# A change to a kernel

A Trainium2 kernel in raw Bass. Each change is traced through the code before it is run; then its result is given, and at the end why.

## The inputs

From the reference program:

~~~python
kernel_name = 'mk_xattn_ffn_d4_seqx_r8_e30cd0'
~~~

The reference program's inputs, by name, type and shape:

~~~text
x: float32 [4, 256, 128]
ctx_1024: float32 [4, 1601, 128]
mask_SxS2_fk1: float32 [256, 1601]
mask_1x1xSxS2_ik0: int32 [1, 1, 256, 1601]
L0_xattn_Wq: float32 [128, 128]
L0_xattn_bq: float32 [128]
L0_xattn_Wk: float32 [128, 128]
L0_xattn_bk: float32 [128]
L0_xattn_Wv: float32 [128, 128]
L0_xattn_bv: float32 [128]
L0_xattn_Wo: float32 [128, 128]
L0_xattn_bo: float32 [128]
L0_ffn_w_gate: float32 [512, 128]
L0_ffn_w_up: float32 [512, 128]
L0_ffn_w_down: float32 [128, 512]
L1_xattn_Wk: float32 [128, 128]
L1_xattn_Wv: float32 [128, 128]
L1_xattn_bv: float32 [128]
L1_xattn_Wq: float32 [128, 128]
L1_xattn_bq: float32 [128]
L1_xattn_Wo: float32 [128, 128]
L1_xattn_bo: float32 [128]
L1_ffn_ln1_w: float32 [128]
L1_ffn_ln1_b: float32 [128]
L1_ffn_w_qkv: float32 [128, 384]
L1_ffn_w_proj: float32 [128, 128]
L1_ffn_ln2_w: float32 [128]
L1_ffn_ln2_b: float32 [128]
L1_ffn_gate_w: float32 [128, 8]
L1_ffn_gate_b: float32 [8]
L1_ffn_w1: float32 [8, 128, 512]
L1_ffn_w2: float32 [8, 512, 128]
L2_xattn_w_q: float32 [128, 1024]
L2_xattn_w_k: float32 [128, 1024]
L2_xattn_w_v: float32 [128, 1024]
L2_xattn_w_o: float32 [1024, 128]
L2_ffn_clip_x: float32 [1]
L2_ffn_clip_down: float32 [1]
L2_ffn_w_gate: float32 [352, 128]
L2_ffn_w_up: float32 [352, 128]
L2_ffn_w_down: float32 [128, 352]
L3_xattn_Wq: float32 [128, 128]
L3_xattn_bq: float32 [128]
L3_xattn_Wk: float32 [128, 128]
L3_xattn_bk: float32 [128]
L3_xattn_Wv: float32 [128, 128]
L3_xattn_bv: float32 [128]
L3_xattn_Wo: float32 [128, 128]
L3_xattn_bo: float32 [128]
L3_ffn_U1: float32 [128, 32]
L3_ffn_V1: float32 [32, 512]
L3_ffn_b1: float32 [512]
L3_ffn_U2: float32 [512, 32]
L3_ffn_V2: float32 [32, 128]
L3_ffn_b2: float32 [128]
~~~

## The kernel

This version passes the check below. Parts that the changes do not touch are left out, as marked.

~~~python
from contextlib import ExitStack
import numpy as np
import concourse.bass as bass
from concourse import mybir
F32 = mybir.dt.float32
BF16 = mybir.dt.bfloat16
I32 = mybir.dt.int32
ALU = mybir.AluOpType
ACT = mybir.ActivationFunctionType
X = mybir.AxisListType.X
P = 128
D = 128
B, S, SC = 4, 256, 1601
TT = B * S // P
KT = (SC + P - 1) // P
SCP = KT * P
HEADS = 16
ROUND = 12582912.0
LOWEST = -3.0e38
# ... lines 20 to 24 left out
EXPERTS, HID = 8, 512
# ... lines 26 to 29 left out
def pipelined(eng, total, unroll, lag, step, peel=1):
# ... lines 31 to 39 left out
class Link:
    def __init__(self, eng, sem, per_step=0):
        self.eng, self.sem, self.per_step = eng, sem, per_step
        self.base, self.n = 0, 0
    def at(self, t):
# ... lines 45 to 49 left out
class Core:
    def __init__(self, nc, ctx, inp):
        self.nc, self.ctx, self.inp = nc, ctx, inp
# ... lines 53 to 55 left out
        self.xnT = self.sb(ctx, "xnT", [P, B * S], F32)
        self.ctxT = self.sb(ctx, "ctxT", [P, B, SCP], F32)
        self.ident = self.sb(ctx, "ident", [P, P], F32)
# ... lines 59 to 61 left out
        self.bank = [ctx.enter_context(nc.psum_tensor(f"bank{i}", [P, 512], F32)) for i in range(4)]
        self.wide = [ctx.enter_context(nc.psum_tensor(f"wide{i}", [P, 1024], F32)) for i in range(2)]
        self.bank += [w[:, 512 * i:512 * (i + 1)] for w in self.wide for i in range(2)]
    def sb(self, ctx, name, shape, dt):
        return ctx.enter_context(self.nc.sbuf_tensor(name, shape, dt))
    def sem(self, name):
        self.sems.append(self.nc.alloc_semaphore(name=name))
        return self.sems[-1]
# ... lines 70 to 73 left out
def start_stage(core):
    nc = core.nc
    loaded, made = core.sem("start_loaded"), core.sem("start_made")
    with nc.Block() as block:
        @block.sync
        def _(sp):
            sp.dma_start(core.x[:, :, :], core.inp["x"].rearrange("(t p) d -> p t d", p=P)).then_inc(loaded, 16)
            sp.dma_start(core.ident[:, :], core.inp["ident"]).then_inc(loaded, 16)
            sp.wait_ge(loaded, 16 * 2)
        @block.vector
        def _(dve):
            dve.memset(core.ones[:, :], 1.0)
            dve.memset(core.eps[:, :], LN_EPS)
            dve.wait_ge(loaded, 16 * 2)
            dve.tensor_copy(core.identb[:, :], core.ident[:, :]).then_inc(made, 1)
            dve.wait_ge(made, 1)
def layernorm_stage(core, name, src, dst, dstT=None, affine=None, loads=()):
# ... lines 91 to 101 left out
        block = ctx.enter_context(nc.Block())
        @block.sync
        def _(sp):
            n = 0
            if affine:
                for i in range(2):
                    sp.dma_start(wb[:, i, :], affine[i].partition_broadcast(P)).then_inc(affine_in, 16)
            for tile, dram in loads:
                sp.dma_start(tile, dram).then_inc(loaded, 16)
                n += 1
            if n:
                sp.wait_ge(loaded, 16 * n)
        @block.scalar
        def _(act):
            act.wait_ge(dev_ready, 1)
            act.activation(std[:, :], var[:, :], ACT.Sqrt).then_inc(dev_done, 1)
            if dstT is not None:
                act.wait_ge(turned, 1)
                act.activation(dstT[:, 0:512], core.bank[0][:, :], ACT.Copy).then_inc(copied, 1)
        @block.tensor
        def _(pe):
            if dstT is not None:
                for t in range(TT):
                    pe.wait_ge(normed, t + 1)
                    ins = pe.transpose(core.bank[t // 4][:, (t % 4) * P:(t % 4 + 1) * P], dst[:, t, :], core.ident[:, :])
                    if t % 4 == 3:
                        ins.then_inc(turned, 1)
# ... lines 129 to 159 left out
def split_project_stage(core, name, w, bias, scale, from_ctx, k_parts, q_stack, v_rows, clear, late_loads):
    nc = core.nc
    cols = SCP if from_ctx else B * S
# ... lines 163 to 175 left out
    cleared, late = core.sem(name + "_cleared"), core.sem(name + "_late")
    k_stored = [core.sem(f"{name}_k_stored{i}") for i in range(2)]
    v_stored = [core.sem(f"{name}_v_stored{i}") for i in range(2)]
    with ExitStack() as ctx:
# ... lines 180 to 185 left out
        block = ctx.enter_context(nc.Block())
        kbank, vbank, qbank = core.bank[0:2], core.bank[2:4], core.bank[4:6]
        @block.sync
        def _(sp):
            if from_ctx:
                def load(v, k):
                    if isinstance(v, int) and 2 * v + k >= nb:
                        return
                    if not isinstance(v, int) or v > 0:
                        sp.wait_ge(v_ready, ng * (2 * v + k - 1))
                    sp.dma_start(ctxb[:, k, :], core.inp["ctxT"][:, 2 * v + k, :]).then_inc(ctx_in[k], 16)
                pipelined(sp, nb, 2, 0, load)
            for tile, dram in late_loads:
                sp.dma_start(tile, dram).then_inc(late, 16)
            if late_loads:
                sp.wait_ge(late, 16 * len(late_loads))
# ... lines 202 to 225 left out
        def _(pe):
# ... lines 227 to 229 left out
            def step(v, k):
                b = 2 * v + k
                first = isinstance(v, int) and b == 0
                src = ctxb[:, k, :] if from_ctx else core.xnT[:, :]
# ... lines 234 to 252 left out
        def _(act):
# ... lines 254 to 257 left out
            def step(v, k):
# ... lines 259 to 262 left out
                for c in range(n_ck):
                    act.wait_ge(k_ready, n_ck * b + c + 1)
                    act.activation(kf[:, k, c * ck:(c + 1) * ck], kbank[c % 2][:, 0:ck], ACT.Identity,
                                   bias=bias[:, 1:2]).then_inc(k_evac, 1)
# ... lines 267 to 277 left out
        def _(dve):
# ... lines 279 to 289 left out
            def step(v, k):
# ... lines 291 to 294 left out
                for g, (kt, m) in enumerate(groups):
# ... lines 296 to 299 left out
                    src = vbank[g % 2][:, 0:m * P].rearrange("p (t h d) -> p t h d", t=m, h=HEADS)
# ... lines 301 to 310 left out
def attention_stage(core, name, acc, wo, heads, dh, nk, load_operands, dmas, load_values, scores_rhs, lhs, vtile, mask):
# ... lines 312 to 314 left out
    UN = 8
    RING = UN // 2
    EXP, TURN, RECIP, PV, OUT, ACC = 1, 3, 3, 4, 5, 6
# ... lines 318 to 331 left out
    with ExitStack() as ctx:
        sc = core.sb(ctx, name + "_sc", [P, 4, nk], F32)
        pr = core.sb(ctx, name + "_pr", [P, 4, kts * P], F32)
        prT = core.sb(ctx, name + "_prT", [P, 2, kts, P], F32)
        mx = core.sb(ctx, name + "_mx", [P, 2, nch], F32)
        nmx = core.sb(ctx, name + "_nmx", [P, 4], F32)
        tot = core.sb(ctx, name + "_tot", [P, 4], F32)
        rtot = core.sb(ctx, name + "_rtot", [P, 4], F32)
        u_sb = core.sb(ctx, name + "_u", [P, 2, P], F32)
        block = ctx.enter_context(nc.Block())
# ... lines 342 to 345 left out
        def place(u):
            return (u // heads, u % heads) if heads > 1 else (u, 0)
# ... lines 348 to 351 left out
        def _(sp):
            def step(v, k):
                u = RING * v + k
                if not isinstance(v, int) or v > 0:
                    sp.wait_ge(scores_ready, nch * (2 * u - 6))
                load_operands(sp, *place(u), k, loaded[k])
                if not isinstance(v, int) or v > 0:
                    sp.wait_ge(pv_done, 2 * u - 6)
                load_values(sp, *place(u), k, v_loaded[k])
            pipelined(sp, units, RING, 0, step)
        @block.tensor
        def _(pe):
            def score_chunk(v, k, c):
# ... lines 365 to 370 left out
                at, w = chunks[c]
                pe.matmul(s_bank[c][:, 0:w], lhs(k // 2, k % 2), scores_rhs(k // 2, b, at, w),
                          start=True, stop=True).then_inc(scores_ready, 1)
            def turn_group(v, k, g):
                t = UN * v + k - TURN
                kt, m = groups[g]
                bank, before = turns(v, k, g)
# ... lines 378 to 386 left out
            def value_group(v, k, g):
                t, c = UN * v + k - PV, (k - PV) // 2
                bank, before = turns(v, k - PV + TURN, g)
# ... lines 390 to 419 left out
        def copy_group(eng, copy, v, k, g):
            t = UN * v + k - TURN
            kt, m = groups[g]
# ... lines 423 to 429 left out
        def _(act):
            copy = lambda out, src: act.activation(out, src, ACT.Copy)
            def step(v, k):
                if live(v, k, TURN):
                    copy_group(act, copy, v, k, 0)
                if live(v, k, EXP):
                    t = UN * v + k - EXP
                    slot = (k - EXP) % 4
# ... lines 438 to 441 left out
                    act.activation(pr[:, slot, 0:nk], sc[:, slot, :], ACT.Exp, bias=nmx[:, slot:slot + 1],
                                   scale=1.0, accum_out=tot[:, slot:slot + 1]).then_inc(exp_done, 1)
# ... lines 444 to 448 left out
        def _(dve):
# ... lines 450 to 453 left out
            def maxima(v, k, cs):
                t = UN * v + k
                for c in cs:
                    at, w = chunks[c]
# ... lines 458 to 463 left out
            def step(v, k):
                if live(v, k, ACC):
# ... lines 466 to 471 left out
                    slot = (k - ACC) % 4
# ... lines 473 to 486 left out
                if live(v, k, RECIP):
                    slot = (k - RECIP) % 4
# ... lines 489 to 491 left out
def turned_attention_stage(core, name, acc, wo, nk, ring, share, lags, load_operands, dmas, load_values, ks, qs, qx, vs, mask,
                           maskT):
    nc = core.nc
    ROWS, EXP, PV, OUT, ACC = lags
# ... lines 496 to 513 left out
     u_out, wo_done, recip_done, acc_done, setup, passed) = (core.sem(f"{name}_{s}") for s in names)
# ... lines 515 to 519 left out
    with ExitStack() as ctx:
        junk = core.sb(ctx, name + "_junk", [P, 2, nk], F32) if mask else None
        prT = core.sb(ctx, name + "_prT", [P, 2, kts, S], F32)
        mx = core.sb(ctx, name + "_mx", [P, 2, 2, npc // 2], F32) if mask else None
        nmx = core.sb(ctx, name + "_nmx", [P, 2, 2], F32)
# ... lines 525 to 527 left out
        rtot = core.sb(ctx, name + "_rtot", [P, 2, 2], F32)
        u_sb = core.sb(ctx, name + "_u", [P, 2, S], F32)
        block = ctx.enter_context(nc.Block())
# ... lines 531 to 534 left out
        def place(v, k, lag):
            u = ring * v + k - lag
            if share == 1:
                return u // HEADS, u % HEADS
            return (k - lag) % B, ring // B * v + (k - lag) // B
        @block.sync
        def _(sp):
            def step(v, k):
                u = ring * v + share * k
                if not isinstance(v, int) or v > 0:
                    sp.wait_ge(turned_ready, ng * (u - ring + share))
                load_operands(sp, *place(v, share * k, 0), k, loaded[k])
                if not isinstance(v, int) or v > 0:
                    sp.wait_ge(pv_done, u - ring + share)
                load_values(sp, *place(v, share * k, 0), k, v_loaded[k])
            pipelined(sp, units // share, ring // share, 0, step)
        @block.tensor
        def _(pe):
# ... lines 553 to 566 left out
            def turned_group(v, k, g):
                u, c = ring * v + k - EXP, (k - EXP) % ring
                bank = core.wide[(ng * (k - EXP) + g) % 2]
                kt, m = groups[g]
# ... lines 571 to 574 left out
                for j in range(m):
                    at, keys = (kt + j) * P, min(P, nk - (kt + j) * P)
# ... lines 577 to 581 left out
            def value_group(v, k, g):
                u, c = ring * v + k - PV, (k - PV) % ring
                kt, m = groups[g]
# ... lines 585 to 655 left out
        def _(pool):
            def step(v, k):
                u, c = ring * v + k, k % 2
                chain = lambda ins, n: (ins.then_inc(cut, 1), pool.wait_ge(cut, 3 * u + n))
                pool.wait_ge(max_ready, u + 1)
                if not first(v, k, 0, 2):
                    pool.wait_ge(rows_ready, u - 1)
                chain(pool.tensor_tensor(parts[:, c, :, 0], nmx[:, c, :], zero[:, :], ALU.add), 1)
                chain(pool.tensor_tensor(rest[:, :], nmx[:, c, :], parts[:, c, :, 0], ALU.subtract), 2)
                chain(pool.tensor_tensor(parts[:, c, :, 1], rest[:, :], zero[:, :], ALU.add), 3)
                pool.tensor_tensor(parts[:, c, :, 2], rest[:, :], parts[:, c, :, 1], ALU.subtract).then_inc(cut_done, 1)
            pool.memset(zero[:, :], 0.0).then_inc(setup, 1)
            pool.wait_ge(setup, 1 + nu)
            pipelined(pool, units, ring, 0, step)
        @block.vector
        def _(dve):
# ... lines 672 to 697 left out
            def add_up(v, k):
                u, slot = ring * v + k - ACC, (k - ACC) % 2
# ... lines 700 to 719 left out
def bias_stage(core, name, acc, bv, wo_t, bo):
    nc = core.nc
    spread, mixed, added = core.sem(name + "_spread"), core.sem(name + "_mixed"), core.sem(name + "_added")
# ... lines 723 to 725 left out
        block = ctx.enter_context(nc.Block())
        @block.tensor
        def _(pe):
            pe.wait_ge(spread, 1)
            pe.matmul(core.bank[0][:, 0:D], bvb[:, :], wo_t, start=True, stop=True).then_inc(mixed, 1)
        @block.vector
        def _(dve):
            dve.tensor_scalar(bvb[:, :], core.ones[:, :], bv, None, ALU.mult).then_inc(spread, 1)
            dve.wait_ge(mixed, 1)
            dve.tensor_tensor(row[:, :], core.bank[0][:, 0:D], bo, ALU.add).then_inc(added, 1)
            dve.wait_ge(added, 1)
            dve.tensor_tensor(acc[:, :, :], acc[:, :, :], row[:, :].unsqueeze(1).broadcast_to([P, TT, D]),
                              ALU.add).then_inc(added, 1)
            dve.wait_ge(added, 2)
def wide_project_stage(core, name, heads, dh, wq_blocks, wk_blocks, bq, scale, wv, qk_parts, v_rows):
# ... lines 741 to 743 left out
    width = heads * dh
# ... lines 745 to 752 left out
    with ExitStack() as ctx:
# ... lines 754 to 759 left out
        block = ctx.enter_context(nc.Block())
# ... lines 761 to 767 left out
        def _(sp):
            def load_weights(v, k):
                m = 2 * v + k
                if not isinstance(v, int) or v > 0:
                    sp.wait_ge(qk_ready, 2 * per * (m - 1))
                sp.dma_start(wqb[:, k, :], wq_blocks[m]).then_inc(w_in[k], 16)
                sp.dma_start(wkb[:, k, :, :], wk_blocks[m]).then_inc(w_in[k], 16)
            over_blocks(sp, load_weights)
            def load_ctx(v, k):
                b = 2 * v + k
                if not isinstance(v, int) or v > 0:
                    sp.wait_ge(v_ready, KT * nh * (b - 1))
                sp.dma_start(ctxb[:, k, :], core.inp["ctxT"][:, b, :]).then_inc(ctx_in[k], 16)
            pipelined(sp, B, 2, 0, load_ctx)
        @block.gpsimd
        def _(pool):
# ... lines 784 to 795 left out
            for k in range(2):
                pool.wait_ge(v_stored[k], 16 * B // 2)
        @block.tensor
        def _(pe):
# ... lines 800 to 818 left out
            def values(v, k):
                b = 2 * v + k
                first = isinstance(v, int) and b == 0
                pe.wait_ge(ctx_in[k], 16 * (v + 1))
                for kt in range(KT):
                    for c, (at, w) in enumerate(halves):
                        n = kt * nh + c
                        if not (first and n < 2):
                            pe.wait_ge(v_evac, KT * nh * b + n - 1)
                        pe.matmul(vbank[(KT * nh * k + n) % 2][:, 0:w], ctxb[:, k, kt * P:(kt + 1) * P],
                                  wv[:, at:at + w], start=True, stop=True).then_inc(v_ready, 1)
            pipelined(pe, B, 2, 0, values)
        @block.scalar
        def _(act):
            def queries(v, k):
                m = 2 * v + k
                if not isinstance(v, int) or v > 0:
                    act.wait_ge(qk_stored[k], 16 * v)
                for j in range(per):
                    for c in range(2):
                        act.wait_ge(qk_ready, 2 * per * m + 2 * j + c + 1)
                        act.activation(qk[:, k, j, c * 512:(c + 1) * 512], qkbank[c][:, :], ACT.Copy).then_inc(qk_evac, 1)
            over_blocks(act, queries)
        @block.vector
        def _(dve):
            def queries(v, k):
# ... lines 845 to 847 left out
                for c in range(2):
                    dve.wait_ge(q_ready, 2 * m + c + 1)
                    dve.tensor_scalar(qb[:, k, c * 512:(c + 1) * 512], qbank[c][:, :], bq, scale,
                                      ALU.add, ALU.mult).then_inc(q_evac, 1)
            over_blocks(dve, queries)
            def values(v, k):
                b = 2 * v + k
                if not isinstance(v, int) or v > 0:
                    dve.wait_ge(v_stored[k], 16 * v)
                for kt in range(KT):
                    for c, (at, w) in enumerate(halves):
                        n = kt * nh + c
                        dve.wait_ge(v_ready, KT * nh * b + n + 1)
                        dve.tensor_copy(vb[:, k, at // dh:(at + w) // dh, kt * dh:(kt + 1) * dh],
                                        vbank[(KT * nh * k + n) % 2][:, 0:w].rearrange("p (h d) -> p h d", d=dh)
                                        ).then_inc(v_evac, 1)
            pipelined(dve, B, 2, 0, values)
def ffn0_stage(core, w):
# ... lines 866 to 869 left out
    (sums_ready, x_quantized, x_turned, x_ready, gu_ready, silu_done, h_quantized, h_turned, h_ready, down_ready,
     added) = (core.sem("ffn0_" + s) for s in names)
    with ExitStack() as ctx:
# ... lines 873 to 876 left out
        wq = core.sb(ctx, "ffn0_wq", [P, 3, FF0], BF16)
# ... lines 878 to 890 left out
        block = ctx.enter_context(nc.Block())
# ... lines 892 to 898 left out
        def _(pe):
# ... lines 900 to 906 left out
            def step(v, k):
                t = 2 * v + k
                if live(v, k, 0):
# ... lines 910 to 912 left out
                    pe.matmul(u_bank[k][:, :], xqT[:, bass.ts(t, P)], wq[:, 1, :], start=True, stop=True).then_inc(gu_ready, 1)
                if live(v, k, 1):
# ... lines 915 to 922 left out
                    if not early(v, k, 1, 2):
                        pe.wait_ge(added, t - 2)
# ... lines 925 to 930 left out
        def _(act):
            act.wait_ge(x_turned, 1)
            act.activation(xqT[:, 0:512], tb[0][:, 0:512], ACT.Copy).then_inc(x_ready, 1)
            act.wait_ge(fc, 3)
            def step(v, k):
                t = 2 * v + k
                if live(v, k, 0):
# ... lines 938 to 940 left out
                    act.activation(gs[:, k, :], g_bank[k][:, :], ACT.Silu, scale=fgu[:, 0, bass.ts(t, 1)]).then_inc(silu_done, 1)
                if live(v, k, 1):
# ... lines 943 to 946 left out
                    act.activation(hT[:, j, :], tb[j][:, 0:FF0], ACT.Copy).then_inc(h_ready, 1)
            pipelined(act, TT, 2, 1, step, peel=2)
        @block.vector
        def _(dve):
# ... lines 951 to 976 left out
            def step(v, k):
                t = 2 * v + k
                if live(v, k, 0):
# ... lines 980 to 986 left out
                    if not early(v, k, 0, 2):
                        dve.wait_ge(added, t - 1)
# ... lines 989 to 994 left out
                if live(v, k, 1):
# ... lines 996 to 998 left out
                    dve.scalar_tensor_tensor(tile, d_bank[j][:, 0:D], hf[:, j:j + 1], tile, ALU.mult, ALU.add).then_inc(added, 1)
            pipelined(dve, TT, 2, 1, step, peel=2)
def moe_stage(core, y, zT, w1, w2, gw, gb, rank):
# ... lines 1002 to 1004 left out
    logits_ready, up_ready, gelu_done, down_ready, added = (core.sem("moe_" + s) for s in names)
    w_in = [core.sem(f"moe_w_in{i}") for i in range(2)]
    steps = 2 * EXPERTS
    with ExitStack() as ctx:
# ... lines 1009 to 1014 left out
        block = ctx.enter_context(nc.Block())
# ... lines 1016 to 1021 left out
        def _(sp):
            def step(v, k):
                e = 2 * v + k
                if not isinstance(v, int) or v > 0:
                    sp.wait_ge(down_ready, 2 * (e - 1))
                sp.dma_start(w1b[:, k, :], w1[e]).then_inc(w_in[k], 16)
                sp.dma_start(w2b[:, k, :, :], w2[e]).then_inc(w_in[k], 16)
            pipelined(sp, EXPERTS, 2, 0, step)
        @block.tensor
        def _(pe):
# ... lines 1032 to 1035 left out
            def step(v, k):
# ... lines 1037 to 1045 left out
                if live(v, k, 1):
                    j = (k - 1) % 4
                    pe.wait_ge(gelu_done, 4 * i)
                    if not early(v, k, 1, 2):
                        pe.wait_ge(added, 4 * (i - 2))
# ... lines 1051 to 1057 left out
        def _(act):
            def step(v, k):
                i = 4 * v + k
                for c in range(4):
                    act.wait_ge(up_ready, 4 * i + c + 1)
                    if c == 0 and not early(v, k, 0, 2):
                        act.wait_ge(down_ready, i - 1)
                    act.activation(hid[:, k % 2, c, :], up_bank[c][:, :], ACT.Gelu_apprx_tanh).then_inc(gelu_done, 1)
            pipelined(act, steps, 4, 0, step)
        @block.vector
        def _(dve):
            link = Link(dve, gc)
            wide = lambda a: a.unsqueeze(1).broadcast_to([P, TT, EXPERTS])
# ... lines 1071 to 1079 left out
            def step(v, k):
                if live(v, k, 1):
# ... lines 1082 to 1085 left out
                    for q in range(4):
                        t = 4 * (j % 2) + q
                        tile = y[:, t, :]
                        if not early(v, k, 1, 2):
                            dve.wait_ge(added, 4 * (i - 3) + q + 1)
                        dve.scalar_tensor_tensor(tile, down_bank[j % 2][:, q * D:(q + 1) * D], lg[:, t, bass.ts(e, 1)],
                                                 tile, ALU.mult, ALU.add).then_inc(added, 1)
            pipelined(dve, steps, 4, 1, step)
            dve.wait_ge(added, 4 * steps)
            link(dve.tensor_tensor(core.x[:, :, :], core.x[:, :, :], y[:, :, :], ALU.add))
def ffn2_stage(core, w_gu, w_down, clips):
# ... lines 1097 to 1099 left out
    (chain, w_quantized, w_turned, w_ready, col_ready, col_turned, top_ready, top_spread, exp_done, gu_ready,
     silu_done, gu_read, down_ready, scaled, out_turned, w_copied, xq_ready) = (core.sem("ffn2_" + s) for s in names)
# ... lines 1102 to 1104 left out
    with ExitStack() as ctx:
        sb = lambda n, shape, dt: core.sb(ctx, "ffn2_" + n, shape, dt)
# ... lines 1107 to 1126 left out
        block = ctx.enter_context(nc.Block())
        bank = core.bank
# ... lines 1129 to 1134 left out
        def _(pe):
# ... lines 1136 to 1141 left out
            for r in range(2):
                pe.wait_ge(col_ready, r + 1)
                pe.transpose(bank[7][0:1, 0:P], col[:, :], core.ident[:, :]).then_inc(col_turned, 1)
# ... lines 1145 to 1163 left out
            for c in range(2):
                pe.wait_ge(scaled, c + 1)
# ... lines 1166 to 1170 left out
        def _(act):
            act.activation(sig[:, :], clips, ACT.Exp, scale=-1.0).then_inc(exp_done, 1)
            act.wait_ge(w_turned, 1)
            act.activation(wgu[:, :, :], tb[:, 0:2 * NC * P].rearrange("p (i q) -> p i q", q=P), ACT.Copy).then_inc(w_copied, 1)
            act.activation(wd[:, :, :], tb2[:, 0:NC * P].rearrange("p (i q) -> p i q", q=P), ACT.Copy).then_inc(w_copied, 1)
# ... lines 1176 to 1178 left out
            for n, (c, i) in enumerate(work):
# ... lines 1180 to 1184 left out
                act.activation(gs[0:pad(i), n % 2, :], bank[2 + n % 2][0:pad(i), :], ACT.Silu,
                               scale=fs[0:pad(i), i:i + 1]).then_inc(silu_done, 1)
        @block.vector
        def _(dve):
# ... lines 1189 to 1200 left out
            dve.wait_ge(exp_done, 1)
            link(dve.tensor_scalar(sig[:, :], sig[:, :], 1.0, None, ALU.add))
            link(dve.reciprocal(sig[:, :], sig[:, :]))
            def scale_of(r, data):
# ... lines 1205 to 1207 left out
                dve.tensor_reduce(top[:, :], bank[7][0:1, 0:P], X, ALU.max).then_inc(top_ready, 1)
# ... lines 1209 to 1212 left out
            dve.tensor_scalar(fs[:, :], am[:, :], sx[:, 0:1], None, ALU.mult).then_inc(top_done, 1)
# ... lines 1214 to 1217 left out
            for n, (c, i) in enumerate(work):
                dve.wait_ge(silu_done, n + 1)
                dve.scalar_tensor_tensor(h[0:pad(i), i, c * 512:(c + 1) * 512], bank[4 + n % 2][0:pad(i), :],
                                         fs[0:pad(i), NC + i:NC + i + 1], gs[0:pad(i), n % 2, :],
                                         ALU.mult, ALU.mult).then_inc(gu_read, 1)
# ... lines 1223 to 1228 left out
            for c in range(2):
                dve.wait_ge(down_ready, c + 1)
                dve.tensor_scalar(oT[:, c * 512:(c + 1) * 512], bank[2 + c][:, :], fs[:, 2 * NC:], None,
                                  ALU.mult).then_inc(scaled, 1)
# ... lines 1233 to 1236 left out
def ffn3_stage(core, u1, v1, b1, u2, v2, b2):
    nc = core.nc
    names = ("p_ready", "p_out", "h_ready", "gelu_done", "q_ready", "q_out", "o_ready", "biased", "added", "stored")
    p_ready, p_out, h_ready, gelu_done, q_ready, q_out, o_ready, biased, added, stored = (core.sem("ffn3_" + s) for s in names)
    NC = FF3 // P
    with ExitStack() as ctx:
        pT = core.sb(ctx, "ffn3_pT", [RANK, B * S], F32)
        hT = core.sb(ctx, "ffn3_hT", [P, 2, NC, 512], F32)
        qT = core.sb(ctx, "ffn3_qT", [RANK, B * S], F32)
        block = ctx.enter_context(nc.Block())
        bank = core.bank
        half = lambda c: slice(c * 512, (c + 1) * 512)
        @block.tensor
        def _(pe):
            for c in range(2):
                pe.matmul(bank[c][0:RANK, :], u1, core.xnT[:, half(c)], start=True, stop=True).then_inc(p_ready, 1)
# ... lines 1253 to 1271 left out
        def _(act):
            for c in range(2):
                for i in range(NC):
                    act.wait_ge(h_ready, NC * c + i + 1)
                    act.activation(hT[:, c, i, :], bank[2 + i][:, :], ACT.Gelu_apprx_tanh, bias=b1[:, i:i + 1]).then_inc(gelu_done, 1)
        @block.vector
        def _(dve):
            for c in range(2):
                dve.wait_ge(p_ready, c + 1)
                dve.tensor_copy(pT[:, half(c)], bank[c][0:RANK, :]).then_inc(p_out, 1)
            dve.tensor_tensor(core.x[:, :, :], core.x[:, :, :], b2.unsqueeze(1).broadcast_to([P, TT, D]), ALU.add).then_inc(biased, 1)
            for c in range(2):
                dve.wait_ge(q_ready, c + 1)
                dve.tensor_copy(qT[:, half(c)], bank[c][0:RANK, :]).then_inc(q_out, 1)
            dve.wait_ge(biased, 1)
            for c in range(2):
                dve.wait_ge(o_ready, c + 1)
                dve.tensor_tensor(core.x[:, 4 * c:4 * c + 4, :], core.x[:, 4 * c:4 * c + 4, :],
                                  bank[6 + c][:, :].rearrange("p (t d) -> p t d", d=D), ALU.add).then_inc(added, 1)
        @block.sync
        def _(sp):
            out = core.inp["out"].rearrange("(t p) d -> p t d", p=P)
            for c in range(2):
                sp.wait_ge(added, c + 1)
                sp.dma_start(out[:, 4 * c:4 * c + 4, :], core.x[:, 4 * c:4 * c + 4, :]).then_inc(stored, 16)
            sp.wait_ge(stored, 32)
def small_head_layer(core, name, acc, mask_tile, turned, from_ctx, qkv_w, worep, qk_bias, v_bias, wo_t, bo, late_loads=()):
    nc = core.nc
    nb, cols = (B, SCP) if from_ctx else (1, B * S)
# ... lines 1301 to 1304 left out
    v_rows = nc.dram_tensor(name + "_v_rows", (nb, P, HEADS, cols // P * VCOLS), F32, kind="Internal").ap()
# ... lines 1306 to 1309 left out
    with ExitStack() as ctx:
# ... lines 1311 to 1331 left out
        def load_values(sp, b, h, k, sem):
            values = v_rows[b, :, h, :] if from_ctx else v_rows[0, :, h, :]
            sp.dma_start(vs[:, k, :, :], values.rearrange("p (t d) -> p t d", d=VCOLS)).then_inc(sem, 16)
# ... lines 1335 to 1339 left out
        else:
            def cut(tile, k, n, start, size):
                return tile[:, k // share, k % share * n + start:k % share * n + start + size]
            turned_attention_stage(core, name + "_attn", acc, worep, nk, ring, share,
                                   (1, 2, 3, 4, 4) if from_ctx else (2, 4, 5, 6, 7), load, 3, load_values,
                                   lambda k, start, size: cut(ks, k, nk, start, size),
                                   lambda k, qt: cut(qs, k, S, qt * P, P), lambda k: cut(qx, k, S, 0, S),
                                   lambda k, kt: vs[:, k // share, k % share * kts + kt, :], mask_tile, turned[0])
def wide_head_layer(core, name, acc, heads, dh, wq_blocks, wk_blocks, bq, wv, worep, zeros):
    nc = core.nc
    blocks = heads * dh // P
    per = heads // blocks
    qk = nc.dram_tensor(name + "_qk", (blocks, P, per, B * S), F32, kind="Internal").ap()
    v_rows = nc.dram_tensor(name + "_v_rows", (B, P, heads, KT * dh), F32, kind="Internal").ap()
    wide_project_stage(core, name + "_proj", heads, dh, wq_blocks, wk_blocks, bq, float(dh) ** -0.5, wv, qk, v_rows)
    with ExitStack() as ctx:
        qs = core.sb(ctx, name + "_qs", [P, 4, S], F32)
        vs = core.sb(ctx, name + "_vs", [P, 4, KT, dh], F32)
        def load(sp, b, h, k, sem):
            m, j = (h // per, h % per) if per > 1 else (h, 0)
            sp.dma_start(qs[:, k, :], qk[m, :, j, bass.ds(b * S, S)]).then_inc(sem, 16)
        def load_values(sp, b, h, k, sem):
            sp.dma_start(vs[:, k, :, :], v_rows[b, :, h, :].rearrange("p (t d) -> p t d", d=dh)).then_inc(sem, 16)
        attention_stage(core, name + "_attn", acc, worep, heads, dh, SC, load, 1, load_values,
# ... lines 1364 to 1369 stand in the diff
        @block.vector
        def _(dve):
            dve.memset(tile, 0.0).then_inc(done, 1)
            dve.wait_ge(done, 1)
def build(nc, inp):
    with ExitStack() as top:
        core = Core(nc, top, inp)
        start_stage(core)
        with ExitStack() as ctx:
            sb = lambda n, shape, dt=F32: core.sb(ctx, n, shape, dt)
            w, worep, wot = sb("a0_w", [P, 3, D]), sb("a0_worep", [P, HEADS, D + 1]), sb("a0_wot", [P, D])
            cols, bo = sb("a0_cols", [P, 3]), sb("a0_bo", [P, D])
            mask = sb("a0_mask", [P, 2, SC])
            layernorm_stage(core, "ln0a", core.x, core.xn, core.xnT, loads=[
                (w[:, :, :], inp["a0_w"]), (worep[:, :, :], inp["a0_worep"]), (wot[:, :], inp["a0_wot"]),
                (cols[:, :], inp["a0_cols"]), (bo[:, :], inp["a0_bo"].partition_broadcast(P)),
                (mask[:, :, :], inp["mask0"].rearrange("(t p) k -> p t k", p=P))])
            scaled = core.sem("a0_mask_scaled")
            with nc.Block() as block:
                @block.vector
                def _(dve):
                    dve.tensor_scalar(mask[:, :, :], mask[:, :, :], -1e9, None, ALU.mult).then_inc(scaled, 1)
                    dve.wait_ge(scaled, 1)
# ... lines 1393 to 1401 left out
        with ExitStack() as ctx:
            sb = lambda n, shape, dt=F32: core.sb(ctx, n, shape, dt)
            wv, wot, cols, bo = sb("a1_wv", [P, D]), sb("a1_wot", [P, 1, D]), sb("a1_cols", [P, 2]), sb("a1_bo", [P, D])
            zeros = sb("a1_zeros", [P, 512])
# ... lines 1406 to 1411 left out
                            cols[:, 0:1], wv, wot, lambda qt, at, n: zeros[:, 0:n])
        core.end_layer()
        with ExitStack() as ctx:
            sb = lambda n, shape, dt=F32: core.sb(ctx, n, shape, dt)
            y = sb("f1_y", [P, TT, D])
            layernorm_stage(core, "ln1f", core.x, y)
            with ExitStack() as inner:
                sbi = lambda n, shape, dt=F32: core.sb(inner, n, shape, dt)
                w, worep, zeros = sbi("m1_w", [P, 3, D]), sbi("m1_worep", [P, HEADS, D + 1]), sbi("m1_zeros", [P, 512])
                layernorm_stage(core, "ln1s", y, core.xn, core.xnT, affine=(inp["ln1_w"], inp["ln1_b"]), loads=[
                    (w[:, :, :], inp["m1_w"]), (worep[:, :, :], inp["m1_worep"])])
                zero_mask_stage(core, "m1_zeroed", zeros[:, :])
                small_head_layer(core, "m1", y, None, (None,), False,
                                 w, worep, zeros, None, None, None)
            gw, gb, rank = sb("e1_gw", [P, EXPERTS]), sb("e1_gb", [P, EXPERTS]), sb("e1_rank", [P, EXPERTS])
            layernorm_stage(core, "ln1e", y, core.xn, core.xnT, affine=(inp["ln2_w"], inp["ln2_b"]), loads=[
                (gw[:, :], inp["e1_gw"]), (gb[:, :], inp["e1_gb"].partition_broadcast(P)),
                (rank[:, :], inp["rank"].partition_broadcast(P))])
            moe_stage(core, y, core.xnT, inp["e1_w1"], inp["e1_w2"], gw[:, :], gb[:, :], rank[:, :])
# ... lines 1431 to 1442 stand in the diff
            wgu, wdn, clips = sb("f2_wgu", [P, 6, D]), sb("f2_wdn", [P, FF2]), sb("f2_clips", [P, 2])
            layernorm_stage(core, "ln2f", core.x, core.xn, core.xnT, loads=[
                (wgu[:, :, :], inp["f2_wgu"]), (wdn[:, :], inp["f2_wdn"]),
                (clips[:, 0:1], inp["f2_clip_x"].partition_broadcast(P)),
                (clips[:, 1:2], inp["f2_clip_down"].partition_broadcast(P))])
            ffn2_stage(core, wgu[:, :, :], wdn[:, :], clips[:, :])
        core.end_layer()
        with ExitStack() as ctx:
            sb = lambda n, shape, dt=F32: core.sb(ctx, n, shape, dt)
            w, worep, wot = sb("a3_w", [P, 3, D]), sb("a3_worep", [P, HEADS, D + 1]), sb("a3_wot", [P, D])
            cols, bo = sb("a3_cols", [P, 3]), sb("a3_bo", [P, D])
            mask, maskT = sb("a3_mask", [P, 2, SC]), sb("a3_maskT", [P, KT, S], BF16)
            with ExitStack() as inner:
                seen = core.sb(inner, "a3_seen", [P, 2, SC], I32)
                seenT = core.sb(inner, "a3_seenT", [P, KT, S], I32)
                layernorm_stage(core, "ln3a", core.x, core.xn, core.xnT, loads=[
                    (w[:, :, :], inp["a3_w"]), (worep[:, :, :], inp["a3_worep"]), (wot[:, :], inp["a3_wot"]),
                    (cols[:, :], inp["a3_cols"]), (bo[:, :], inp["a3_bo"].partition_broadcast(P)),
                    (seen[:, :, :], inp["mask3"].rearrange("(t p) k -> p t k", p=P)),
                    (seenT[:, :, :], inp["mask3T"].rearrange("(t p) q -> p t q", p=P))])
                scaled3 = core.sem("a3_mask_scaled")
                with nc.Block() as block:
                    @block.vector
                    def _(dve):
                        dve.tensor_scalar(mask[:, :, :], seen[:, :, :], 0.0, MASKED, ALU.is_equal,
                                          ALU.mult).then_inc(scaled3, 1)
                        dve.tensor_scalar(maskT[:, :, :], seenT[:, :, :], 0.0, MASKED, ALU.is_equal,
                                          ALU.mult).then_inc(scaled3, 1)
                        dve.wait_ge(scaled3, 2)
# ... lines 1472 to 1483 left out
def lay_out(inputs):
    g = {k: np.asarray(v) for k, v in inputs.items()}
    a = {"x": g["x"].reshape(B * S, D), "ident": np.eye(P, dtype=np.float32)}
    ctxT = np.zeros((P, B, SCP), np.float32)
# ... lines 1488 to 1494 left out
    def replicate(wo_rows, dh, sums=0):
        H = wo_rows.shape[0] // dh
        tile = max(dh, 32)
        out = np.zeros((P, H, D + sums), np.float32)
        for j in range(P // tile):
            if sums:
                out[j * tile + dh, :, D] = 1.0
            out[j * tile:j * tile + dh, :, :D] = wo_rows.reshape(H, dh, D).transpose(1, 0, 2)
        return out
    for n, pre in (("a0", "L0_xattn_"), ("a3", "L3_xattn_")):
        a[n + "_w"] = np.stack([g[pre + k].T for k in ("Wq", "Wk", "Wv")], 1)
        a[n + "_worep"] = replicate(g[pre + "Wo"].T, 8, 1)
        a[n + "_wot"] = g[pre + "Wo"].T
        a[n + "_cols"] = np.stack([g[pre + k] for k in ("bq", "bk", "bv")], 1)
        a[n + "_bo"] = g[pre + "bo"]
    a["f0_w"] = np.stack([g["L0_ffn_w_gate"].T, g["L0_ffn_w_up"].T,
                          g["L0_ffn_w_down"].T.reshape(4, P, D).transpose(1, 0, 2).reshape(P, FF0)], 1)
    a["a1_wq"], a["a1_wk"], a["a1_wv"] = g["L1_xattn_Wq"].T, g["L1_xattn_Wk"], g["L1_xattn_Wv"].T
    a["a1_wot"], a["a1_bo"] = g["L1_xattn_Wo"].T, g["L1_xattn_bo"]
    a["a1_cols"] = np.stack([g["L1_xattn_bq"], g["L1_xattn_bv"]], 1)
    a["m1_w"] = g["L1_ffn_w_qkv"].reshape(D, 3, D)
    a["m1_worep"] = replicate(g["L1_ffn_w_proj"], 8, 1)
    for k in ("ln1_w", "ln1_b", "ln2_w", "ln2_b"):
        a[k] = g["L1_ffn_" + k]
# ... lines 1519 to 1532 stand in the diff
    a["f2_wdn"] = g["L2_ffn_w_down"]
    a["f2_clip_x"], a["f2_clip_down"] = g["L2_ffn_clip_x"], g["L2_ffn_clip_down"]
    a["f3_u1"], a["f3_v1"] = g["L3_ffn_U1"], g["L3_ffn_V1"]
    a["f3_b1"] = g["L3_ffn_b1"].reshape(4, P).T
    a["f3_u2"] = g["L3_ffn_U2"].reshape(4, P, RANK).transpose(1, 0, 2)
    a["f3_v2"], a["f3_b2"] = g["L3_ffn_V2"], g["L3_ffn_b2"]
    return {k: np.ascontiguousarray(v) for k, v in a.items()}
def kernel(**inputs):
    import concourse.bacc as bacc
    from concourse.bass_utils import run_bass_kernel_spmd
    nc = bacc.Bacc("TRN2", target_bir_lowering=False, num_devices=1)
    arrays = lay_out(inputs)
    inp = {n: nc.dram_tensor("in_" + n, a.shape, mybir.dt.from_np(a.dtype), kind="ExternalInput").ap()
           for n, a in arrays.items()}
    inp["out"] = nc.dram_tensor("out_x", (B * S, D), F32, kind="ExternalOutput").ap()
    build(nc, inp)
    r = run_bass_kernel_spmd(nc, [{"in_" + n: a for n, a in arrays.items()}], core_ids=[0])
    return r.results[0]["out_x"].reshape(B, S, D)
~~~

## The check

Each version is built for the chip and then run in the instruction-level simulator with its race detector on. The run must end, and the outputs must be finite and agree with the reference within bounds. A version can fail by a data race, a semaphore race, a deadlock, NaN or inf, wrong values, a read of memory that it has not written, or a refusal by the build. The simulator fills memory that was never written with NaN and refuses most reads of bytes that still belong to an earlier tile.

## Change 1, to the kernel above

~~~diff
--- before.py
+++ after.py
@@ -1364,6 +1364,229 @@
                         lambda k, b, at, w: core.ctxT[:, b, at:at + w],
                         lambda k, qt: qs[:, k, qt * P:(qt + 1) * P],
                         lambda k, kt: vs[:, k, kt, :], zeros)
+def pair_layer(core, name, acc, wq, wk, wv, wo):
+    nc = core.nc
+    DH, GROUPS = 64, B * HEADS // 2
+    STEPS, SPARE = 2 * GROUPS, KT * P - SC
+    RING = core.bank[0:3]
+    U_BANK, S_WIDE = core.bank[3], core.wide
+    SLOTS = ("T0", "T1", "X0", "T2", "T3", "X1", "O", "T4", "T5", "X2", "T6", "X3")
+    BY_ACT = {0, 1, 2, 3, 4, 7, 8, 10}
+    names = ("scored", "drained", "max_ready", "exp_done", "item_ready", "freed_by_act", "freed_by_dve", "pv_done",
+             "u_out", "recip_done", "added", "cleared")
+    (scored, drained, max_ready, exp_done, item_ready, freed_by_act, freed_by_dve, pv_done, u_out, recip_done, added,
+     cleared) = (core.sem(f"{name}_{s}") for s in names)
+    def has(s, k):
+        kind = SLOTS[k][0]
+        return 1 <= s <= STEPS if kind == "T" else 2 <= s <= STEPS + 1 if kind == "O" else (s + 2) // 2 < GROUPS
+    made, by_act, by_dve = {}, {}, {}
+    n_made = n_act = n_dve = 0
+    for s in range(-2, STEPS + 2):
+        for k in range(len(SLOTS)):
+            if has(s, k):
+                n_made += 1
+                if k in BY_ACT:
+                    n_act += 1
+                else:
+                    n_dve += 1
+            made[s, k], by_act[s, k], by_dve[s, k] = n_made, n_act, n_dve
+    PIECES = [(0, 1024), (1024, SC - 1024)]
+    def score_count(s, p, h):
+        return 4 * s + 2 * p + h + 1
+    with ExitStack() as ctx:
+        kT = core.sb(ctx, name + "_kT", [P, 2, SC], F32)
+        vt = core.sb(ctx, name + "_vt", [P, 2, KT, P], F32)
+        qT = core.sb(ctx, name + "_qT", [P, 2, S], F32)
+        sc = core.sb(ctx, name + "_sc", [P, 2, 2, KT * P], F32)
+        prT = core.sb(ctx, name + "_prT", [P, 2 * KT, P], F32)
+        u_sb = core.sb(ctx, name + "_u", [P, 2, P], F32)
+        zeros = core.sb(ctx, name + "_zeros", [P, 1024], F32)
+        mx = core.sb(ctx, name + "_mx", [P, 2, 2, 2], F32)
+        nmx = core.sb(ctx, name + "_nmx", [P, 2, 2], F32)
+        tot = core.sb(ctx, name + "_tot", [P, 4, 2], F32)
+        rtot = core.sb(ctx, name + "_rtot", [P, 2, 2], F32)
+        block = ctx.enter_context(nc.Block())
+        def place(s):
+            g = s // 2
+            return g // 8, g % 8, g % 2, s % 2
+        def flat(g):
+            return sc[:, g % 2, :, :].rearrange("p h c -> p (h c)")
+        @block.tensor
+        def _(pe):
+            def bank_free(s, k):
+                if k >= 3:
+                    before, j = s, k - 3
+                else:
+                    before, j = s - 1, k + len(SLOTS) - 3
+                if before >= -2:
+                    if j in BY_ACT:
+                        if by_act[before, j]:
+                            pe.wait_ge(freed_by_act, by_act[before, j])
+                    elif by_dve[before, j]:
+                        pe.wait_ge(freed_by_dve, by_dve[before, j])
+            def scores(s, p):
+                _, _, slot, qt = place(s)
+                if p == 0 and qt == 0:
+                    pe.wait_ge(freed_by_act, by_act[s - 2, 11])
+                    pe.wait_ge(freed_by_dve, by_dve[s - 2, 11])
+                at, width = PIECES[p]
+                for c in range(0, width, 512):
+                    w = min(512, width - c)
+                    for h in range(2):
+                        if c == 0 and score_count(s, p, h) > 2:
+                            pe.wait_ge(drained, score_count(s, p, h) - 2)
+                        rows = slice(DH * h, DH * (h + 1))
+                        ins = pe.matmul(S_WIDE[h][:, c:c + w], qT[rows, slot, qt * P:(qt + 1) * P],
+                                        kT[rows, slot, at + c:at + c + w], start=True, stop=True)
+                        if c + w == width:
+                            ins.then_inc(scored, 1)
+            def turn(s, k, i):
+                t = s - 1
+                bank_free(s, k)
+                if i == 0:
+                    pe.wait_ge(cleared, 1)
+                    pe.wait_ge(exp_done, 2 * t + 1)
+                if i == 3:
+                    pe.wait_ge(exp_done, 2 * t + 2)
+                for j in range(4 * i, min(4 * i + 4, 2 * KT)):
+                    ins = pe.transpose(RING[k % 3][:, (j % 4) * P:(j % 4 + 1) * P], flat(t)[:, j * P:(j + 1) * P],
+                                       core.ident[:, :])
+                ins.then_inc(item_ready, 1)
+            def project(s, k, i):
+                b, p, _, _ = place(s + 2)
+                bank = RING[k % 3]
+                cols = slice(p * P, (p + 1) * P)
+                bank_free(s, k)
+                if s % 2 == 0:
+                    w = min(512, SC - 512 * i)
+                    ins = pe.matmul(bank[:, 0:w], wk[:, cols], core.ctxT[:, b, 512 * i:512 * i + w], start=True, stop=True)
+                    if i == 3:
+                        ins = pe.matmul(bank[:, 128:128 + S], wq[:, cols], core.xnT[:, b * S:(b + 1) * S],
+                                        start=True, stop=True)
+                else:
+                    for kt in range(4 * i, min(4 * i + 4, KT)):
+                        ins = pe.matmul(bank[:, (kt % 4) * P:(kt % 4 + 1) * P], core.ctxT[:, b, kt * P:(kt + 1) * P],
+                                        wv[:, cols], start=True, stop=True)
+                ins.then_inc(item_ready, 1)
+            def emit(s, k):
+                if not has(s, k):
+                    return
+                kind, i = SLOTS[k][0], int(SLOTS[k][1:] or 0)
+                if kind == "T":
+                    turn(s, k, i)
+                elif kind == "X":
+                    project(s, k, i)
+                else:
+                    t = s - 2
+                    _, p, _, _ = place(t)
+                    bank_free(s, k)
+                    pe.wait_ge(u_out, t + 1)
+                    pe.matmul(U_BANK[:, P:2 * P], u_sb[0:DH, t % 2, :], wo[0:DH, p, :], start=True, stop=True)
+                    pe.matmul(RING[k % 3][:, 0:P], u_sb[DH:P, t % 2, :], wo[DH:P, p, :],
+                              start=True, stop=True).then_inc(item_ready, 1)
+            def values(s):
+                t = s - 1
+                _, _, slot, _ = place(t)
+                pe.wait_ge(freed_by_act, by_act[s, 10])
+                if t % 2 == 0:
+                    pe.wait_ge(freed_by_dve, by_dve[s - 2, 11])
+                if t > 0:
+                    pe.wait_ge(u_out, t)
+                if t > 1:
+                    pe.wait_ge(added, 2 * (t - 2) + 2)
+                if t > 0:
+                    pe.wait_ge(added, 2 * (t - 1) + 1)
+                for kt in range(KT):
+                    for h in range(2):
+                        ins = pe.matmul(U_BANK[DH * h:DH * (h + 1), 0:P], vt[:, slot, kt, DH * h:DH * (h + 1)],
+                                        prT[:, KT * h + kt, :], start=(kt == 0), stop=(kt == KT - 1))
+                ins.then_inc(pv_done, 1)
+            for s in range(-2, STEPS + 2):
+                if 0 <= s < STEPS:
+                    scores(s, 0)
+                for k in range(0, 6):
+                    emit(s, k)
+                if 0 <= s < STEPS:
+                    scores(s, 1)
+                for k in range(6, 12):
+                    emit(s, k)
+                if 1 <= s <= STEPS:
+                    values(s)
+        def take(eng, copy, scaled, s, k, freed):
+            if not has(s, k):
+                return
+            kind, i = SLOTS[k][0], int(SLOTS[k][1:] or 0)
+            bank = RING[k % 3]
+            eng.wait_ge(item_ready, made[s, k])
+            if kind == "T":
+                m = min(4, 2 * KT - 4 * i)
+                copy(prT[:, 4 * i:4 * i + m, :], bank[:, 0:m * P].rearrange("p (t q) -> p t q", q=P)).then_inc(freed, 1)
+            elif s % 2 == 0:
+                _, _, slot, _ = place(s + 2)
+                w = min(512, SC - 512 * i)
+                if i == 3:
+                    scaled(qT[:, slot, :], bank[:, 128:128 + S])
+                copy(kT[:, slot, 512 * i:512 * i + w], bank[:, 0:w]).then_inc(freed, 1)
+            else:
+                _, _, slot, _ = place(s + 2)
+                m = min(4, KT - 4 * i)
+                copy(vt[:, slot, 4 * i:4 * i + m, :], bank[:, 0:m * P].rearrange("p (t q) -> p t q", q=P)).then_inc(freed, 1)
+        @block.scalar
+        def _(act):
+            copy = lambda out, src: act.activation(out, src, ACT.Copy)
+            for s in range(-2, STEPS + 2):
+                for k in (0, 1, 2, 3, 4, 7, 8, 10):
+                    take(act, copy, None, s, k, freed_by_act)
+                if 0 <= s < STEPS:
+                    act.wait_ge(max_ready, s + 1)
+                    for h in range(2):
+                        if h == 0 and s >= 4:
+                            act.wait_ge(recip_done, s - 3)
+                        act.activation(sc[:, s % 2, h, 0:SC], sc[:, s % 2, h, 0:SC], ACT.Exp, bias=nmx[:, s % 2, h:h + 1],
+                                       scale=1.0, accum_out=tot[:, s % 4, h:h + 1]).then_inc(exp_done, 1)
+        @block.vector
+        def _(dve):
+            scaled = lambda out, src: dve.tensor_scalar(out, src, DH ** -0.5, None, ALU.mult)
+            dve.memset(zeros[:, :], 0.0)
+            dve.memset(sc[:, :, :, SC:], 0.0).then_inc(cleared, 1)
+            dve.wait_ge(cleared, 1)
+            def drain(s, p):
+                at, w = PIECES[p]
+                for h in range(2):
+                    if p == 0 and h == 0 and s >= 2:
+                        dve.wait_ge(item_ready, made[s - 1, 10])
+                    dve.wait_ge(scored, score_count(s, p, h))
+                    dve.tensor_tensor_reduce(sc[:, s % 2, h, at:at + w], S_WIDE[h][:, 0:w], zeros[:, 0:w], 1.0, LOWEST,
+                                             ALU.add, ALU.max, mx[:, s % 2, h, p:p + 1]).then_inc(drained, 1)
+            for s in range(-2, STEPS + 2):
+                if 2 <= s <= STEPS + 1:
+                    t = s - 2
+                    dve.wait_ge(pv_done, t + 1)
+                    dve.tensor_copy(u_sb[:, t % 2, :], U_BANK[:, 0:P]).then_inc(u_out, 1)
+                if 0 <= s < STEPS:
+                    drain(s, 0)
+                take(dve, dve.tensor_copy, scaled, s, 5, freed_by_dve)
+                if 2 <= s <= STEPS + 1:
+                    t = s - 2
+                    b, _, _, qt = place(t)
+                    tile = acc[:, 2 * b + qt, :]
+                    dve.wait_ge(exp_done, 2 * t + 2)
+                    dve.reciprocal(rtot[:, t % 2, :], tot[:, t % 4, :]).then_inc(recip_done, 1)
+                    dve.wait_ge(recip_done, t + 1)
+                    dve.wait_ge(item_ready, made[s, 6])
+                    dve.scalar_tensor_tensor(tile, U_BANK[:, P:2 * P], rtot[:, t % 2, 0:1], tile, ALU.mult,
+                                             ALU.add).then_inc(added, 1)
+                    dve.wait_ge(added, 2 * t + 1)
+                    dve.scalar_tensor_tensor(tile, RING[6 % 3][:, 0:P], rtot[:, t % 2, 1:2], tile, ALU.mult,
+                                             ALU.add).then_inc(added, 1)
+                    dve.sem_inc(freed_by_dve, 1)
+                if 0 <= s < STEPS:
+                    drain(s, 1)
+                    dve.wait_ge(drained, score_count(s, 1, 1))
+                    dve.tensor_reduce(nmx[:, s % 2, :], mx[:, s % 2, :, :], X, ALU.max, negate=True).then_inc(max_ready, 1)
+                take(dve, dve.tensor_copy, scaled, s, 9, freed_by_dve)
+                take(dve, dve.tensor_copy, scaled, s, 11, freed_by_dve)
+            dve.wait_ge(added, 2 * STEPS)
 def zero_mask_stage(core, name, tile):
     done = core.sem(name)
     with core.nc.Block() as block:
@@ -1431,12 +1654,11 @@
         core.end_layer()
         with ExitStack() as ctx:
             sb = lambda n, shape, dt=F32: core.sb(ctx, n, shape, dt)
-            wv, worep, zeros = sb("a2_wv", [P, 1024]), sb("a2_worep", [P, HEADS, D]), sb("a2_zeros", [P, 512])
+            wq, wk, wv = (sb("a2_" + n, [P, HEADS * 64]) for n in ("wq", "wk", "wv"))
+            wo = sb("a2_wo", [P, HEADS // 2, D])
             layernorm_stage(core, "ln2a", core.x, core.xn, core.xnT, loads=[
-                (wv[:, :], inp["a2_wv"]), (worep[:, :, :], inp["a2_worep"])])
-            zero_mask_stage(core, "a2_zeroed", zeros[:, :])
-            wide_head_layer(core, "a2", core.x, HEADS, 64, inp["a2_wq"], inp["a2_wk"], zeros[:, 0:1], wv, worep,
-                            lambda qt, at, n: zeros[:, 0:n])
+                (wq[:, :], inp["a2_wq"]), (wk[:, :], inp["a2_wk"]), (wv[:, :], inp["a2_wv"]), (wo[:, :, :], inp["a2_wo"])])
+            pair_layer(core, "a2", core.x, wq, wk, wv, wo)
         core.end_layer()
         with ExitStack() as ctx:
             sb = lambda n, shape, dt=F32: core.sb(ctx, n, shape, dt)
@@ -1519,14 +1741,8 @@
     a["e1_gw"], a["e1_gb"] = g["L1_ffn_gate_w"], g["L1_ffn_gate_b"]
     a["e1_w1"] = g["L1_ffn_w1"]
     a["e1_w2"] = g["L1_ffn_w2"].reshape(EXPERTS, 4, P, D).transpose(0, 2, 1, 3)
-    a["a2_wq"] = g["L2_xattn_w_q"].reshape(D, 8, P).transpose(1, 0, 2)
-    wk = np.zeros((8, P, 2, P), np.float32)
-    rows = g["L2_xattn_w_k"].T.reshape(8, 2, 64, D)
-    for j in range(2):
-        wk[:, 64 * j:64 * (j + 1), j] = rows[:, j]
-    a["a2_wk"] = wk
-    a["a2_wv"] = g["L2_xattn_w_v"]
-    a["a2_worep"] = replicate(g["L2_xattn_w_o"], 64)
+    a["a2_wq"], a["a2_wk"], a["a2_wv"] = g["L2_xattn_w_q"], g["L2_xattn_w_k"], g["L2_xattn_w_v"]
+    a["a2_wo"] = g["L2_xattn_w_o"].reshape(HEADS // 2, P, D).transpose(1, 0, 2)
     gu = np.ones((2, 3 * P, D), np.float32)
     gu[0, :FF2], gu[1, :FF2] = g["L2_ffn_w_gate"], g["L2_ffn_w_up"]
     a["f2_wgu"] = gu.reshape(6, P, D).transpose(1, 0, 2)
~~~

### Trace

1. Hunks in order.
- Hunk 1 adds `pair_layer`: 12 semaphores; SBUF `kT`, `vt`, `qT`, `sc`, `prT`, `u_sb`, `zeros`, `mx`, `nmx`, `tot`, `rtot`; PSUM `RING` = banks 0 to 2, `U_BANK` = bank 3, `S_WIDE` = both wide tensors. `GROUPS` = 32, `STEPS` = 64, and s runs from -2 to 65.
- Hunk 2 loads `wq`, `wk`, `wv` [128, 1024] and `wo` [128, 8, 128] in `ln2a`, drops `zero_mask_stage` and `wide_head_layer` for layer 2, and calls `pair_layer`.
- Hunk 3 passes the layer 2 weights plainly and reshapes `w_o`.

2. Space and first writers. The new tiles take 12808 + 13312 + 2048 + 26624 + 13312 + 1024 + 4096 bytes per partition plus small tiles. The weights add 16384. That is about 88 KiB, and the printed `Core` tiles add about 31 KiB, far from the limit. The weights are covered by `sp.wait_ge(loaded, 16 * n)`. The load of `core.ctxT` is left out; the removed call read it under that name. The removed zero stage takes its own `done` wait and its Block with it. The new `zeros` and the pad `sc[:, :, :, SC:]` are set before `dve.wait_ge(cleared, 1)`, and `turn` waits on `cleared` too.

3. Shapes and operands. Score chunks are 512, 512, then 512, 65, each inside one bank. X3 on even s writes columns 0:65 and 128:384, which are disjoint. X3 on odd s has kt = 12 only, so m = 1. T6 has j = 24, 25 and m = 2. `scaled` is `None` on ScalarE but is called only for i = 3, slot 11, which belongs to VectorE. Each VectorE instruction has at most one PSUM tensor input, and GpSimd is unused. Whether the passing code uses `sem_inc` or `tensor_tensor_reduce` lies in lines left out.

4. Do row tiles share a bank? Scores for h = 0 go to `S_WIDE[0]` and for h = 1 to `S_WIDE[1]`. The two O matmuls go to `U_BANK` and `RING[0]`. In `values` two groups are open in bank 3, on partitions 0:64 and 64:128. The Trainium skill, page "PSUM — Partial Sum Buffer", states that groups in different quadrants of one bank are independent, so the two `start` flags do not disturb each other.

5. Bank 3. `values(1)` gives `pv_done` = 1. VectorE at s = 2 copies columns 0:128 and gives `u_out` = 1. The O matmul at s = 2 waits `u_out >= 1` before writing 128:256. `values(2)` has t = 1 and waits `added >= 1`, the read of that O result. At the end `values(64)` waits `u_out >= 63` and `added >= 125`, and both are produced at s = 64. No two engines meet in this bank.

6. Scores and softmax. `scores(0, 1)` has counts 3, 4 and waits `drained >= 1, 2`. `scores(1, 0)` waits 3, 4. `drain(s, 0)` overwrites `sc[:, s % 2]` after `made[s - 1, 10]`, the last transpose of t = s - 2. `nmx` is rewritten at s after `dve.wait_ge(exp_done, 2 * t + 2)`. `tot[:, s % 4]` is rewritten after `recip_done >= s - 3`, which is t = s - 4. The `acc` tile of t was last written at t - 2, increment 2t - 2, and VectorE has already passed `added >= 2t - 1`. All of these hold.

7. Keys, queries, values. Group 0 is projected at s = -2 (K, Q) and s = -1 (V). `scores(0, 0)` waits on both counts at [-2, 11]. `values(1)` waits `by_dve[-1, 11]` and `by_act[1, 10]`. The overwrite of `kT` at s = 2g follows an `item_ready` issued after `scores(2g - 1)`, and matmuls complete in program order by the same skill page. The `qT` write has no increment of its own and rides on the `kT` copy behind it on the same FIFO queue.

8. Ring reuse where slots are absent. At s = -2 slot 11 rewrites bank 2 and waits only `by_act[-2, 8]` = 1, while the last reader was the VectorE copy of slot 5. Slot 9 waited `by_dve[-2, 6]` = 1 just before, and that covers it. At s = 1 slot 9 rewrites bank 0 after T2; slot 7 waited `by_act[1, 4]`, which includes slot 3. At s = 63 slot 8 is covered by slot 1's wait on `by_act[62, 10]`. At s = 65 slot 6 waits `u_out >= 64`, a copy queued behind the s = 64 read of bank 0. The edges are sound.

9. Can the waits form a cycle? TensorE `scores(s, 1)` needs `drain(s, 0)`, which needs only `scores(s, 0)` and step s - 1. VectorE's wait for item 6 needs `scores(s, 1)` issued, `by_act[s, 3]` and `u_out`, all earlier. T0 needs the exp of s - 1, which follows `max_ready` from step s - 1. `added` ends at 128 = `2 * STEPS`. No deadlock appears.

10. The release of slot 6. VectorE issues
`dve.scalar_tensor_tensor(tile, RING[6 % 3][:, 0:P], ...).then_inc(added, 1)` and at once `dve.sem_inc(freed_by_dve, 1)`, with no wait on `added >= 2t + 2` between them. Steps -2 to 1 give three VectorE releases each, so the count is 12. At s = 2 slot 5 gives 13 and the `sem_inc` gives 14. Slot 9 has j = 6, not in `BY_ACT`, so `bank_free(2, 9)` waits `freed_by_dve >= 14`. It then runs `pe.matmul(bank[:, 0:w], wk[:, cols], ...)` into `RING[0][:, 0:512]`. Does count 14 prove that the read of bank 0 has finished? The Trainium skill, page "PSUM — Partial Sum Buffer", separates engine instructions from semaphore operations run on the sequencer, and warns that such an increment waits only for earlier instructions to be dispatched, not completed. So 14 can arrive while the read is in flight.

11. Does another wait close step 10? Between slot 6 and slot 9 TensorE waits `by_act[2, 4]` and `by_dve[2, 5]` = 13, both earlier than that read. Its first wait on `added >= 2` comes in `values(3)`, a full step later. Nothing orders the matmul into bank 0 after the VectorE read of columns 0:128. The gap repeats at every s from 2 to 61, and at s = 62, 63 the next T0 rests on the same increment.

12. Could the `sem_inc` overtake the slot 5 copy and meet the wait for 13? Before it VectorE passes `recip_done >= t + 1` and `added >= 2t + 1`, raised by instructions queued behind that copy. The value 14 has one source as well, since the slot 9 copy depends on the matmul that waits for it. A semaphore race is therefore the lesser reading.

13. Weighing. Layout, space, the other reuses and progress close on printed lines. One pair stays unordered on every schedule: the VectorE read of `RING[0][:, 0:128]` and the TensorE write of the same bytes in slot 9, first at s = 2. The race detector should stop there, before any wrong value reaches the output. A refusal of `sem_inc` or a semaphore report is possible but is not shown by the printed lines. The forecast is a data race on PSUM bank 0.

Verdict before the run: it fails with a data race (chance of passing: 17 in 100).

### Result

The version failed with a data race.

~~~text
PsumBankConflict: PSUM bank conflict (core 0): PE WRITE(bank0) and the earlier DVE READ(bank0) both use PSUM bank 0, partitions 0-31, and nothing orders them: the earlier instruction is DVE instruction #2638 and engine PE is only synchronized with DVE instructions through #2637.
Prior Instruction I-15305 : DVE TensorScalarPtr wait:S[a2_added]>=1 out=[dt.float32@x_set:[[1024, 128], [1, 128]]] in=[dt.float32@bank0_set:[[512, 128], [1, 128]], dt.float32@a2_rtot_set+1:[[4, 128], [1, 1]], dt.float32@x_set:[[1024, 128], [1, 128]]] op0=AluOpType.mult reverse0=False op1=AluOpType.add reverse1=False apply_transpose=False is_tensor_scalar_addr=False is_scalar_tensor_tensor=True is_tensor_tensor_scan=False negate_second_output=False  update:S[a2_added]++1
Current Instruction I-7987 :  PE Matmult wait:S[a2_freed_by_dve]>=14 out=[dt.float32@bank0_set:[[512, 128], [1, 512]]] in=[dt.float32@ctxT_set+1024:[[6656, 128], [1, 512]], dt.float32@a2_wk_set+256:[[1024, 128], [1, 128]]] start_tensor_calc=True stop_tensor_calc=True tile_size=(128, 128) tile_position=(0, 0)  update:S[a2_item_ready]++1
~~~

## Trying a fix

Step 10 found this fault. I-15305 is VectorE's read of bank 0 at s = 2, DVE instruction #2638; I-7987 is the slot 9 projection, which passed `a2_freed_by_dve` >= 14. PE is ordered only through #2637. The release must follow `added` = 2.

~~~diff
--- before.py
+++ after.py
@@ -1580,4 +1580,5 @@
                     dve.scalar_tensor_tensor(tile, RING[6 % 3][:, 0:P], rtot[:, t % 2, 1:2], tile, ALU.mult,
                                              ALU.add).then_inc(added, 1)
+                    dve.wait_ge(added, 2 * t + 2)
                     dve.sem_inc(freed_by_dve, 1)
                 if 0 <= s < STEPS:
~~~

The second accumulate raises `added` to 2t + 2, so the new wait makes the release follow its read of bank 0, and slot 9 or the next slot 0 inherits that order. No count changes, and both increments that the wait needs are already queued, so no cycle arises. The other ring releases ride on their copies. The remaining risk is a later fault or wrong values which this early stop at s = 2 hid. Chance of passing: 86 in 100.

The patched version passed the check.

The pass confirms that the missing order was that between the last read of slot 6 and its release; the patched version was not run on a chip. The patch cures the fault and keeps the whole change. It makes VectorE hold `drain(s, 1)` until the accumulate has completed. A wait on `added >= 2 * t + 2` in TensorE before slot 9 would be another place to mend.

## Why change 1 failed

The rule comes from the Trainium skill, page "PSUM — Partial Sum Buffer": a semaphore operation on the sequencer waits only for earlier instructions to be dispatched. A release needs an increment on the reader itself or on a later engine instruction of the same in-order queue, or a wait for that reader's completion or an explicit drain first. Before the change these lines did not exist.

A chip would be exposed too (not run). That page says two engines on one bank and quadrant at once raise `PSUM_COLLISION` and corrupt reads.

The trace in hindsight. Steps 10 and 11 decided it, with the right pair and the count 14.

Step 11 says that "at s = 62, 63 the next T0 rests on the same increment". That is true of the ring's own wait, but it does not extend the gap to those steps. T0 at s = 63 also follows `scores(63, 0)`, which waits `drained >= 251`. T0 at s = 64 waits `exp_done >= 127`, behind `max_ready >= 64`. Both come from VectorE instructions queued after the read. The gap covers s = 2 to 61.

Steps 2 and 3 rested on left-out lines (the `ctxT` load, `sem_inc`, `tensor_tensor_reduce`). The build accepted both instructions, and no semaphore race was reported first. The unsignalled `qT` write of step 7 remains in the patched version, which passed the check; it was not tried on a chip.

To carry over. When a PSUM bank is released by a standalone `sem_inc`, check that the engine first waited for the last reader's completion or was explicitly drained, or that the next writer waits on an increment attached to that reader or to a later engine instruction of the same in-order queue.
